# A change to a kernel

A Trainium2 kernel in raw Bass. Each change is traced through the code before it is run; then its result is given, and at the end why.

## The inputs

The reference program's inputs, by name, type and shape:

~~~text
L0_attn_x: float32 [16, 256, 128]
L0_attn_ln_g: float32 [128]
L0_attn_ln_b: float32 [128]
L0_attn_w_qkv: float32 [1024, 128]
L0_attn_w_out: float32 [128, 512]
L0_ffn_router_w: float32 [128, 8]
L0_ffn_router_b: float32 [8]
L0_ffn_sw1: float32 [128, 256]
L0_ffn_sb1: float32 [256]
L0_ffn_sw2: float32 [256, 128]
L0_ffn_sb2: float32 [128]
L0_ffn_rw1: float32 [8, 128, 256]
L0_ffn_rb1: float32 [8, 256]
L0_ffn_rw2: float32 [8, 256, 128]
L0_ffn_rb2: float32 [8, 128]
L1_attn_ln_w: float32 [128]
L1_attn_ln_b: float32 [128]
L1_attn_uv_w: float32 [640, 128]
L1_attn_uv_b: float32 [640]
L1_attn_gamma: float32 [2, 128]
L1_attn_beta: float32 [2, 128]
L1_attn_w: float32 [127]
L1_attn_o_w: float32 [128, 256]
L1_attn_o_b: float32 [128]
L1_ffn_gate_w: float32 [32, 128]
L1_ffn_gate_bias: float32 [32]
L1_ffn_expert_gate: float32 [32, 64, 128]
L1_ffn_expert_up: float32 [32, 64, 128]
L1_ffn_expert_down: float32 [32, 128, 64]
L1_ffn_shared_gate: float32 [128, 128]
L1_ffn_shared_up: float32 [128, 128]
L1_ffn_shared_down: float32 [128, 128]
~~~

## The kernel

This version passes the check below. Parts that the changes do not touch are left out, as marked.

~~~python
from contextlib import ExitStack
import numpy as np
import concourse.bass as bass
from concourse import mybir
F32 = mybir.dt.float32
F32R = mybir.dt.float32r
BF16 = mybir.dt.bfloat16
ALU = mybir.AluOpType
ACT = mybir.ActivationFunctionType
AX_X = mybir.AxisListType.X
P = 128
SEQS, SEQ, D = 16, 256, 128
G = 2
TOK = G * SEQ
TILES = TOK // P
STEPS = SEQS // G
LAST = STEPS - 1
HEADS, DH, WINDOW = 8, 64, 128
PAIRS = HEADS // 2
UNITS = PAIRS * G
# ... lines 21 to 40 left out
    def at(self, s, i=None):
        done = s * self.per_step + (self.per_step if i is None else i + 1)
        return self.sem, done * self.unit
# ... lines 44 to 53 left out
        self.engine, self.met = engine, {}
    def wait_ge(self, sem, value):
        if value > self.met.get(sem, 0):
            self.met[sem] = value
            self.engine.wait_ge(sem, value)
def two_layers(nc, A, out):
    pe, act, dve, pool, sp = nc.tensor, nc.scalar, nc.vector, nc.gpsimd, nc.sync
    with ExitStack() as ctx:
        def sb(name, shape, dt=F32):
            return ctx.enter_context(nc.sbuf_tensor(name, shape, dt))
        def semaphore(name):
            return ctx.enter_context(nc.semaphore("s_" + name))
        def event(name, per_step=1, unit=1):
            return Event(semaphore(name), per_step, unit)
# ... lines 68 to 74 left out
        wqk = weight("wqk", [P, HEADS * DH])
        wv = weight("wv", [P, HEADS * DH])
        rope0 = weight("rope0", [P, 4, SEQ])
# ... lines 78 to 91 left out
        rope1 = weight("rope1", [P, 2, SEQ])
# ... lines 93 to 95 left out
        relb = weight("relb", [P, 2, SEQ], bass.AP(tensor=A["wext"].tensor, offset=0,
                                                   ap=[[1, P], [P, 2], [1, SEQ]]))
# ... lines 98 to 103 left out
        ident = sb("ident", [P, P])
# ... lines 105 to 114 left out
        shift = sb("shift", [P, TILES])
        y0c, y1c = sb("y0c", [P, 2, TOK], F32R), sb("y1c", [P, 2, TOK], F32R)
        z0c, z1c = sb("z0c", [P, TOK]), sb("z1c", [P, TOK])
        lg0 = sb("lg0", [P, TILES, E0])
        mx0 = sb("mx0", [P, TILES])
        pr0 = sb("pr0", [P, TILES, E0])
        sm0 = sb("sm0", [P, TILES])
        gt0, eq0 = (z1c[:, h * SEQ:(h + 1) * SEQ].rearrange("p (t e f) -> p t e f", e=E0, f=E0)
                    for h in range(2))
        rk0 = sb("rk0", [P, TILES * E0])
        wr0 = sb("wr0", [P, TILES, E0])
        wt0 = sb("wt0", [E0 + 1, TOK])
        qka = sb("qka", [P, 2, TOK])
        qks = sb("qks", [P, 2, TOK])
# ... lines 129 to 139 stand in the diff
        y0r = atc[:, 3, :].rearrange("p (t d) -> p t d", d=D)
        z1r = at[:, 3, :, :].rearrange("p (t h) d -> p t (h d)", h=2)
        z0r = pt[:, 1, 4:8, :]
        lay = pt[:, 1, 4:8, :].rearrange("p a q -> p (a q)")
        er1 = sb("er1", [P, TILES * E1])
        sc1 = sb("sc1", [P, TILES, E1])
        ch1 = sb("ch1", [P, TILES, E1])
        top = sb("top", [P, TILES * GROUPS, 8])
        gs1 = sb("gs1", [P, TILES, GROUPS])
        gt1, eq1 = (er1[:, h * 64:(h + 1) * 64].rearrange("p (t e f) -> p t e f", e=GROUPS, f=GROUPS)
                    for h in range(2))
        rk1 = sb("rk1", [P, TILES * GROUPS])
        gm1 = sb("gm1", [P, TILES * GROUPS])
        mk1 = sb("mk1", [P, TILES, E1])
# ... lines 154 to 157 left out
        ut = [at[:, 3, :, :].rearrange("p h d -> p (h d)"), atc[:, 3, :]]
        qa1, qs1 = qr[:, 2:4, :], kr[:, 2:4, :]
        kb, kk = (pw[:, i, :, :].rearrange("p (g j) k -> p g j k", g=G) for i in range(2))
# ... lines 161 to 165 left out
        hh = [atc[:, n, :] for n in range(3)] + [
            pt[:, n // 2, 4 * (n % 2):4 * (n % 2) + 4, :].rearrange("p a q -> p (a q)") for n in range(3)]
        ps = ctx.enter_context(nc.psum_tensor("ps", [P, 8, 512], F32))
        scratch0 = nc.dram_tensor("scratch0", (E0, TOK), F32).ap()
        scratch1 = nc.dram_tensor("scratch1", (E1, TOK), F32).ap()
        def bank(k):
            return ps[:, k, :]
        LOADED = {n: semaphore("w_" + n) for n in weights}
        X = event("x", 1, 16)
        OUT = event("out", 1, 16)
        SCRATCH0, SCRATCH1 = event("scratch0", 1, 16), event("scratch1", 1, 16)
        WB = [semaphore(f"wb{k}") for k in range(RING)]
        STAGED = [semaphore(f"staged{k}") for k in range(2)]
        CONSTANTS = event("constants")
        VARIANCE, RSTD = [event("variance0", 2), event("variance1", 2)], [event("rstd0", 2), event("rstd1", 2)]
        Y0_ROWS, Z0_ROWS, Y1_ROWS, SHIFT, Z1_ROWS = (event(n) for n in (
            "y0_rows", "z0_rows", "y1_rows", "shift", "z1_rows"))
        Y0_TURNED, Z0_TURNED, Y1_TURNED, Z1_TURNED = (event(n) for n in (
            "y0_turned", "z0_turned", "y1_turned", "z1_turned"))
        Y0_HIGH, Y0_LOW, Y1_HIGH, Y1_LOW, Z0_COLS, Z1_COLS = (event(n) for n in (
            "y0_high", "y0_low", "y1_high", "y1_low", "z0_cols", "z1_cols"))
# ... lines 187 to 196 stand in the diff
        UP0, GELU, DOWN0 = (event(n, 2 * (E0 + 1)) for n in ("up0", "gelu", "down0"))
        HID_DVE, HID_POOL = event("hid_dve", E0), event("hid_pool", E0)
        ATTENTION_OUT, BIAS_OUT = event("attention_out"), event("bias_out")
        LAY0, ROWS0, X1, X1S = event("lay0"), event("rows0"), event("x1"), event("x1s")
        LOGITS1, LOGITS1_COPIED, LOGITS1_TURNED, EXP1, WEIGHTS1, WEIGHTS1_TURNED, WT1 = (
            event(n) for n in ("logits1", "logits1_copied", "logits1_turned", "exp1", "weights1",
                               "weights1_turned", "wt1"))
        UV, UV_SILU, AFFINE, SWAPPED1, TURNED1, ROPED1 = (event(n, k) for n, k in (
            ("uv", 3), ("uv_silu", 3), ("affine", 2), ("swapped1", 2), ("turned1", 2), ("roped1", 2)))
        V1, V1_BIASED, V1_SILU, QK1, KERNEL1, KV1, GATED = (event(n, 2) for n in (
            "v1", "v1_biased", "v1_silu", "qk1", "kernel1", "kv1", "gated"))
        GATE, SILU, UP, HH_WEIGHED, DOWN = (event(n, CH1 + 1) for n in (
            "gate", "silu", "up", "hh_weighed", "down"))
        HH_POOL, HH_DVE = event("hh_pool", CH1 - 2), event("hh_dve", 2)
        GATED_OUT, LAY1, ROWS1, OUT_ROWS = event("gated_out"), event("lay1"), event("rows1"), event("out_rows")
        HIGH, LOW = event("high", 14), event("low", 14)
# ... lines 213 to 217 left out
        def hh_event(s, c):
            if c < 0:
                return HH_WEIGHED.at(s, 0)
            return HH_POOL.at(s, c) if c < CH1 - 2 else HH_DVE.at(s, c - (CH1 - 2))
        def spread(ap, dims):
            return bass.AP(tensor=ap.tensor, offset=ap.offset, ap=[list(ap.ap[0])] + [list(d) for d in dims])
        def seqs(ap):
            return ap.rearrange("p (g t) -> p g t", g=G)
        def table(rope, i):
            return spread(rope[:, i, :], [(0, G), (1, SEQ)])
# ... lines 228 to 234 left out
        def staging(n):
            name, c = staged[n]
            chunks = 2 if name == "sgu" else 4
            half = gu[:, n % 2, :].rearrange("p (c k) -> p c k", k=P)[:, 0:chunks, :]
# ... lines 239 to 241 left out
            return half, src, parts
        def sp_program():
# ... lines 244 to 249 left out
            def stage(n):
                if n >= 2:
                    w.wait_ge(*LOW.at(0, SPLIT_STAGED + n - 2))
                half, src, _ = staging(n)
                sp.dma_start(half, src).then_inc(STAGED[n % 2], 16)
# ... lines 255 to 271 left out
            def weights_layer1(s, n):
# ... lines 273 to 284 left out
                for par in range(2):
                    src = bass.AP(tensor=scratch1.tensor, offset=(4 * n + par) * TOK,
                                  ap=[[0, 64], [2 * TOK, 2], [1, TOK]])
                    sp.dma_start(wb[64 * par:64 * par + 64, 2 * k:2 * k + 2, :], src).then_inc(WB[k], 16)
# ... lines 289 to 314 left out
        def pe_program():
            w = Waits(pe)
            freed = {}
            def take(k):
                if k in freed:
                    w.wait_ge(*freed[k])
            def turn_rows(src, k, done, emptied):
                take(k)
                for t in range(TILES):
                    m = pe.transpose(bank(k)[:, t * P:(t + 1) * P], src[:, t, :], ident[:, :])
                m.then_inc(*done.one)
                freed[k] = emptied
# ... lines 327 to 342 left out
            def project(s, p, k):
                w.wait_ge(LOADED["wqk"], 16)
                w.wait_ge(*Z0_COLS.at(s))
                take(k)
                pe.matmul(bank(k), wqk[:, p * P:(p + 1) * P], z0c[:, :],
                          start=True, stop=True).then_inc(*PROJECTED.one)
                freed[k] = QKA.at(s, p)
            def values(s, t, k):
                w.wait_ge(LOADED["wv"], 16)
                take(k)
                pe.matmul(bank(k), z0c[:, t * P:(t + 1) * P], wv[:, :],
                          start=True, stop=True).then_inc(*VALUES.one)
                freed[k] = VALUE_ROWS.at(s, t)
            def scores(s, u):
                p, g, r = u // G, u % G, u % 2
                take(2 * r)
                take(2 * r + 1)
                for par in range(2):
                    pe.matmul(ps[:, 2 * r + par, P:3 * P], short_ident[:, :],
                              mask[:, :, :].rearrange("p q k -> p (q k)"), start=True, stop=False,
                              skip_group_check=True)
                w.wait_ge(*ROPED.at(s, p))
                for qt in range(2):
                    for par in range(2):
                        rows = slice(64 * par, 64 * par + 64)
                        q0 = g * SEQ + qt * P
                        m = pe.matmul(ps[:, 2 * r + par, qt * SEQ:(qt + 1) * SEQ], qr[rows, p, q0:q0 + P],
                                      kr[rows, p, g * SEQ:(g + 1) * SEQ], start=False, stop=True,
                                      skip_group_check=True)
# ... lines 372 to 386 stand in the diff
                    freed[4 + par] = pt_event(s, u, par)
            def weigh(s, u):
                p, g = u // G, u % G
                for par in range(2):
# ... lines 391 to 413 stand in the diff
                take(6)
                wide = bank(6)[0:E0, :]
                pe.matmul(wide, rw0[:, 0, :], y0c[:, 0, :], start=True, stop=False)
                pe.matmul(wide, rw0[:, 0, :], y0c[:, 1, :], start=False, stop=False)
                pe.matmul(wide, rw0[:, 1, :], y0c[:, 0, :], start=False, stop=True).then_inc(*LOGITS0.one)
                freed[6] = LOGITS0_COPIED.at(s)
            def turn_logits0(s):
                w.wait_ge(*LOGITS0_COPIED.at(s))
                take(7)
                for t in range(TILES):
                    m = pe.matmul(bank(7)[:, t * E0:(t + 1) * E0], wt0[0:E0, t * P:(t + 1) * P],
                                  ident[0:E0, 0:E0], start=True, stop=True)
                m.then_inc(*LOGITS0_TURNED.one)
                freed[7] = LOGITS0_LESS.at(s)
            def turn_weights0(s):
                w.wait_ge(*WEIGHTS0.at(s))
                take(7)
                for t in range(TILES):
                    m = pe.transpose(bank(7)[0:E0, t * P:(t + 1) * P], wr0[:, t, :], ident[:, :])
                m.then_inc(*WEIGHTS0_TURNED.one)
                freed[7] = WT0.at(s)
            def up0(s, e):
                w.wait_ge(*LOW.at(0, SPLIT_W1 + 2))
                w.wait_ge(*Y0_LOW.at(s))
                for c in range(2):
                    n = 2 * place0(e) + c
                    take(n % 4)
                    long_product(n % 4, w1[:, 0, e, c * P:(c + 1) * P], w1[:, 1, e, c * P:(c + 1) * P],
                                 y0c).then_inc(*UP0.one)
                    freed[n % 4] = GELU.at(s, n)
            def down0(s, e):
                w.wait_ge(LOADED["w2"], 16)
                for c in range(2):
                    n = 2 * place0(e) + c
                    if e == E0:
                        w.wait_ge(*GELU.at(s, n))
                    else:
                        w.wait_ge(*(HID_POOL if c else HID_DVE).at(s, e))
                    if n == 0:
                        take(7)
                    pe.matmul(bank(7), w2[:, e, c, :], hid[:, n % 4, :], start=n == 0,
                              stop=n == 2 * E0 + 1).then_inc(*DOWN0.one)
# ... lines 456 to 463 stand in the diff
                w.wait_ge(LOADED["b2"], 16)
                w.wait_ge(*WT0.at(s))
                pe.matmul(bank(7), b2[:, :], wt0[:, :], start=False, stop=False).then_inc(*BIAS_OUT.one)
            def rows0(s, k):
                w.wait_ge(*LAY0.at(s))
                take(k)
                for t in range(TILES):
                    m = pe.transpose(bank(k)[:, t * P:(t + 1) * P], lay[:, t * P:(t + 1) * P], ident[:, :])
                m.then_inc(*ROWS0.one)
                freed[k] = X1.at(s)
            def rows1(s, k):
                w.wait_ge(*LAY1.at(s))
                take(k)
                for t in range(TILES):
                    m = pe.transpose(bank(k)[:, t * P:(t + 1) * P], lay[:, t * P:(t + 1) * P], ident[:, :])
                m.then_inc(*ROWS1.one)
                freed[k] = OUT_ROWS.at(s)
            def logits1(s):
                w.wait_ge(*Y1_LOW.at(s))
                w.wait_ge(*LOW.at(0, SPLIT_GW))
                take(7)
# ... lines 485 to 488 left out
                freed[7] = LOGITS1_COPIED.at(s)
            def turn_logits1(s):
                w.wait_ge(*LOGITS1_COPIED.at(s))
                take(7)
                for t in range(TILES):
                    m = pe.matmul(bank(7)[:, t * E1:(t + 1) * E1], wt1[0:E1, t * P:(t + 1) * P],
                                  ident[0:E1, 0:E1], start=True, stop=True)
                m.then_inc(*LOGITS1_TURNED.one)
                freed[7] = EXP1.at(s)
            def turn_weights1(s):
                w.wait_ge(*WEIGHTS1.at(s))
                take(6)
                for t in range(TILES):
                    m = pe.transpose(bank(6)[0:E1, t * P:(t + 1) * P], wr1[:, t, :], ident[:, :])
                m.then_inc(*WEIGHTS1_TURNED.one)
                freed[6] = WT1.at(s)
            def uv(s, c, i, k):
                w.wait_ge(LOADED["uvw"], 16)
                w.wait_ge(*Z1_COLS.at(s))
                take(k)
                pe.matmul(bank(k), uvw[:, c * P:(c + 1) * P], z1c[:, :],
                          start=True, stop=True).then_inc(*UV.one)
                freed[k] = UV_SILU.at(s, i)
            def v1(s, h, k):
                take(k)
# ... lines 514 to 518 left out
                freed[k] = V1_BIASED.at(s, h)
            def qk1(s, g, k):
                w.wait_ge(*ROPED1.at(s, 1))
                take(k)
                for jb in range(2):
                    j0 = g * SEQ + jb * P
                    m = pe.matmul(bank(k)[:, jb * SEQ:(jb + 1) * SEQ], qa1[:, 1, j0:j0 + P],
                                  qa1[:, 0, g * SEQ:(g + 1) * SEQ], start=True, stop=True)
                m.then_inc(*QK1.one)
                freed[k] = KERNEL1.at(s, g)
            def kv1(s, g, k):
                w.wait_ge(*KERNEL1.at(s, g))
                w.wait_ge(*V1_SILU.at(s, 1))
                take(k)
                for ec in range(2):
                    for jb in range(2):
                        m = pe.matmul(bank(k)[:, ec * SEQ:(ec + 1) * SEQ],
# ... lines 536 to 538 left out
                freed[k] = GATED.at(s, g)
            def up1(s, c):
# ... lines 541 to 545 left out
                take(bg)
                long_product(bg, *gate, y1c).then_inc(*GATE.one)
                freed[bg] = SILU.at(s, c + 1)
                take(bu)
                long_product(bu, *upw, y1c).then_inc(*UP.one)
                freed[bu] = HH_WEIGHED.at(s, c + 1)
            def down1(s, c):
# ... lines 553 to 555 left out
                if c < 0:
                    take(7)
                pe.matmul(bank(7), sd[:, :] if c < 0 else ed[:, c, :], hh[(c + 1) % len(hh)], start=c < 0,
                          stop=c == CH1 - 1).then_inc(*DOWN.one)
                freed[7] = LAY1.at(s)
            def gated_out(s):
                w.wait_ge(LOADED["wo1"], 16)
                w.wait_ge(*GATED.at(s, 1))
# ... lines 564 to 566 left out
            def layer0(s):
                scores(s, 0)
                for t in range(TILES):
                    values(s, t, 4 + t)
                scores(s, 1)
# ... lines 572 to 574 left out
                scores(s, 2)
# ... lines 576 to 578 left out
                scores(s, 3)
# ... lines 580 to 582 left out
                scores(s, 4)
                turn(s, 3)
                weigh(s, 2)
                scores(s, 5)
                turn(s, 4)
                weigh(s, 3)
                scores(s, 6)
                turn(s, 5)
                weigh(s, 4)
                turn_weights0(s)
                scores(s, 7)
                turn(s, 6)
                weigh(s, 5)
                if s:
                    logits1(s - 1)
                turn(s, 7)
                weigh(s, 6)
                if s:
                    turn_logits1(s - 1)
# ... lines 602 to 612 stand in the diff
                    down0(s, e)
                    if e + 2 < E0:
                        up0(s, e + 2)
                    if e == 4 and s:
                        turn_weights1(s - 1)
            w.wait_ge(*CONSTANTS.at(0))
            turn_y0(0, 5)
            turn_z0(0, 6)
            project(0, 0, 4)
            project(0, 1, 5)
            for s in range(STEPS):
                layer0(s)
                x, more = s - 1, s < LAST
                if s:
                    up1(x, -1)
# ... lines 628 to 698 left out
        def act_program():
# ... lines 700 to 703 left out
            def copy(dst, src, done):
                act.activation(dst, src, ACT.Copy).then_inc(*done.one)
            def affine_cols(dst, k, g, b, done):
                w.wait_ge(LOADED["cols"], 16)
                act.activation(dst[:, :], bank(k), ACT.Identity, bias=cols[:, b:b + 1],
                               scale=cols[:, g:g + 1]).then_inc(*done.one)
            def y0_high(s, k):
                w.wait_ge(*Y0_TURNED.at(s))
                copy(y0c[:, 0, :], bank(k), Y0_HIGH)
            def y1_high(s, k):
                w.wait_ge(*Y1_TURNED.at(s))
                copy(y1c[:, 0, :], bank(k), Y1_HIGH)
# ... lines 716 to 719 left out
                w.wait_ge(*Z1_TURNED.at(s))
                affine_cols(z1c, k, C_LN1G, C_LN1B, Z1_COLS)
            def qka_copy(s, p, k):
                w.wait_ge(*PROJECTED.at(s, p))
                w.wait_ge(*(ROPED.at(s, p - 2) if p >= 2 else ROPED.at(s - 1, p + 2)))
                copy(qka[:, p % 2, :], bank(k), QKA)
            def value_rows(s, t, k):
                w.wait_ge(*VALUES.at(s, t))
                w.wait_ge(*WEIGHED.at(s - 1))
                copy(vr[:, t, :, 0:DH], bank(k).rearrange("p (h d) -> p h d", d=DH), VALUE_ROWS)
            def exps(s, u):
                r = u % 2
                w.wait_ge(*MAXIMA.at(s, u))
                if u < 2:
# ... lines 734 to 754 stand in the diff
                w.wait_ge(*BIAS_OUT.at(s - 1))
                copy(wt0[0:E0, :], bank(6)[0:E0, :], LOGITS0_COPIED)
            def exp0(s):
                w.wait_ge(*LOGITS0_LESS.at(s))
                act.activation(pr0[:, :, :], lg0[:, :, :], ACT.Exp).then_inc(*EXP0.one)
            def wt0_copy(s):
                w.wait_ge(*WEIGHTS0_TURNED.at(s))
                copy(wt0[0:E0, :], bank(7)[0:E0, :], WT0)
            def gelu(s, e):
                for c in range(2):
                    n = 2 * place0(e) + c
                    w.wait_ge(*UP0.at(s, n))
                    if n < 4:
                        w.wait_ge(*TRANSPOSED.at(s, 2 * (6 + n // 2) + 1))
                    else:
                        w.wait_ge(*DOWN0.at(s, n - 4))
                    act.activation(hid[:, n % 4, :], bank(n % 4), ACT.Gelu,
                                   bias=cols[:, C_B1 + 2 * e + c:C_B1 + 2 * e + c + 1],
                                   scale=1.0).then_inc(*GELU.one)
            def lay0(s):
                w.wait_ge(*DOWN0.at(s))
                copy(lay[:, :], bank(7), LAY0)
            def lay1(s):
                w.wait_ge(*DOWN.at(s))
                if s + 1 < LAST:
                    w.wait_ge(*Z0_TURNED.at(s + 2))
                act.activation(lay[:, :], bank(7), ACT.Identity, bias=cols[:, C_OB:C_OB + 1],
                               scale=1.0).then_inc(*LAY1.one)
            def z1_rows(s):
                w.wait_ge(*SHIFT.at(s))
                for t in range(TILES):
                    m = act.activation(z1r[:, t, :], y1r[:, t, :], ACT.Identity, bias=shift[:, t:t + 1],
                                       scale=rstd[:, 1, t:t + 1])
                m.then_inc(*Z1_ROWS.one)
            def logits1_copy(s):
                w.wait_ge(*LOGITS1.at(s))
                w.wait_ge(*SCRATCH1.at(s - 1))
                copy(wt1[0:E1, :], bank(7)[0:E1, :], LOGITS1_COPIED)
            def exp1(s):
                w.wait_ge(*LOGITS1_TURNED.at(s))
                act.activation(er1[:, :], bank(7)[:, 0:TILES * E1], ACT.Exp, scale=-1.0).then_inc(*EXP1.one)
            def wt1_copy(s):
                w.wait_ge(*WEIGHTS1_TURNED.at(s))
                copy(wt1[:, :], bank(6)[0:E1, :], WT1)
            def uv_silu(s, c, i, dst, k):
# ... lines 800 to 802 left out
                act.activation(dst, bank(k), ACT.Silu, bias=cols[:, C_UVB + c:C_UVB + c + 1],
                               scale=1.0).then_inc(*UV_SILU.one)
            def affine1(s):
                w.wait_ge(*UV_SILU.at(s, 0))
                for i in range(2):
                    act.activation(qa1[:, i, :], bs[:, :], ACT.Identity, bias=cols[:, C_BETA + i:C_BETA + i + 1],
                                   scale=cols[:, C_GAMMA + i:C_GAMMA + i + 1]).then_inc(*AFFINE.one)
            def v1_silu(s, h):
                w.wait_ge(*V1_BIASED.at(s, h))
                act.activation(vrow[h][:, :, :], vrow[h][:, :, :], ACT.Silu).then_inc(*V1_SILU.one)
            def silu(s, c):
                w.wait_ge(*GATE.at(s, c + 1))
                if c >= 2:
                    w.wait_ge(*hh_event(s, c - 3))
                act.activation(sgl[:, (c + 1) % 3, :], bank(2 * ((c + 1) % 2)), ACT.Silu).then_inc(*SILU.one)
            def layer0(s):
                exps(s, 0)
# ... lines 820 to 856 stand in the diff
                    if e == 6 and s:
                        wt1_copy(s - 1)
            w.wait_ge(*CONSTANTS.at(0))
            y0_high(0, 5)
            z0_cols(0, 6)
            qka_copy(0, 0, 4)
            qka_copy(0, 1, 5)
            for s in range(STEPS):
                layer0(s)
                x, more = s - 1, s < LAST
                lay0(s)
                if s:
                    for c in range(-1, 5):
                        silu(x, c)
# ... lines 871 to 913 left out
        def dve_program():
            w = Waits(dve)
            def own(instruction):
                instruction.then_inc(*DVE_OWN.one())
                w.wait_ge(*DVE_OWN.last())
            def variance(layer, src):
                for t in range(TILES):
                    m = dve.bn_stats(stats[:, layer, t, :], src[:, t, :])
                own(m)
                for t in range(TILES):
                    m = dve.bn_aggr(mv[:, layer, t, :], stats[:, layer, t, :])
                own(m)
                dve.tensor_scalar(ve[:, layer, :], mv[:, layer, :, 1], EPS, None,
                                  ALU.add).then_inc(*VARIANCE[layer].one)
            def normalise(layer, dst, src, done):
                for t in range(TILES):
                    m = dve.tensor_scalar(dst[:, t, :], src[:, t, :], mv[:, layer, t, 0:1],
                                          rstd[:, layer, t:t + 1], ALU.subtract, ALU.mult)
# ... lines 932 to 957 left out
            def z1_shift(s):
                w.wait_ge(*RSTD[1].at(s, 1))
                dve.scalar_tensor_tensor(out=shift[:, :], in0=mv[:, 1, :, 0], scalar=-1.0, in1=rstd[:, 1, :],
                                         op0=ALU.mult, op1=ALU.mult).then_inc(*SHIFT.one)
# ... lines 962 to 973 left out
            def rope_straight(s, p):
# ... lines 975 to 980 left out
                dve.tensor_tensor(seqs(rtmp[:, h, :]), seqs(qka[:, h, :]), table(rope0, 0), ALU.mult)
                own(dve.tensor_tensor(seqs(qka[:, h, :]), seqs(qka[:, h, :]), table(rope0, 2), ALU.mult))
            def rope_add(s, p):
                h = p % 2
                w.wait_ge(*TURNED_K.at(s, p))
                dve.tensor_tensor(kr[:, p, :], kr[:, p, :], rtmp[:, h, :], ALU.add)
                w.wait_ge(*TURNED_Q.at(s, p))
                dve.tensor_tensor(qr[:, p, :], qr[:, p, :], qka[:, h, :], ALU.add).then_inc(*ROPED.one)
            def maxima(s, u):
                r = u % 2
                w.wait_ge(*SCORES.at(s, u))
                w.wait_ge(*(EXPS.at(s, u - 2) if u >= 2 else EXPS.at(s - 1, UNITS - 2 + u)))
                dve.tensor_reduce(
                    nmax[:, r, :], ps[:, 2 * r:2 * r + 2, :].rearrange("p b (q k) -> p (b q) k", k=SEQ),
                    AX_X, ALU.max, negate=True).then_inc(*MAXIMA.one)
            def pt_copy(s, u):
                w.wait_ge(*TRANSPOSED.at(s, 2 * u))
                if u >= 2:
# ... lines 999 to 1018 stand in the diff
                dve.tensor_tensor(gt[:, :, :, :], other, self_, ALU.is_gt)
                own(dve.tensor_tensor(eq[:, :, :, :], other, self_, ALU.is_equal))
                own(dve.tensor_tensor(eq[:, :, :, :], eq[:, :, :, :],
                                      spread(tri[:, :, :], [(0, TILES), (E0, n), (1, n)]), ALU.mult))
                own(dve.tensor_tensor(gt[:, :, :, :], gt[:, :, :, :], eq[:, :, :, :], ALU.add))
                own(dve.tensor_reduce(rk[:, :], gt[:, :, :, :].rearrange("p t e f -> p (t e) f"),
                                      AX_X, ALU.add))
            def route0_logits(s):
                w.wait_ge(LOADED["rb0"], 16)
                w.wait_ge(LOADED["tri"], 16)
                w.wait_ge(*LOGITS0_TURNED.at(s))
                own(dve.tensor_tensor(lg0[:, :, :], bank(7)[:, 0:TILES * E0].rearrange(
                    "p (t e) -> p t e", e=E0), spread(rb0[:, :], [(0, TILES), (1, E0)]), ALU.add))
                own(dve.tensor_reduce(mx0[:, :], lg0[:, :, :], AX_X, ALU.max))
                dve.tensor_tensor(lg0[:, :, :], lg0[:, :, :], spread(mx0[:, :], [(1, TILES), (0, E0)]),
                                  ALU.subtract).then_inc(*LOGITS0_LESS.one)
            def route0_softmax(s):
                w.wait_ge(*EXP0.at(s))
                own(dve.tensor_reduce(sm0[:, :], pr0[:, :, :], AX_X, ALU.add))
                own(dve.reciprocal(mx0[:, :], sm0[:, :]))
                own(dve.tensor_tensor(pr0[:, :, :], pr0[:, :, :], spread(mx0[:, :], [(1, TILES), (0, E0)]),
                                      ALU.mult))
            def route0_weights(s):
                rank(gt0, eq0, rk0, pr0[:, :, :], E0)
                dve.scalar_tensor_tensor(
                    out=wr0[:, :, :].rearrange("p t e -> p (t e)"), in0=rk0[:, :], scalar=2.0,
                    in1=pr0[:, :, :].rearrange("p t e -> p (t e)"), op0=ALU.is_lt,
                    op1=ALU.mult).then_inc(*WEIGHTS0.one)
            def hidden(s, e):
# ... lines 1048 to 1050 left out
                dve.tensor_tensor(hid[:, n % 4, :], hid[:, n % 4, :], wb[:, e, :],
                                  ALU.mult).then_inc(*HID_DVE.one)
# ... lines 1053 to 1065 left out
            def route1_scores(s):
                w.wait_ge(LOADED["gb"], 16)
                w.wait_ge(*EXP1.at(s))
                own(dve.tensor_scalar(er1[:, :], er1[:, :], 1.0, None, ALU.add))
                own(dve.reciprocal(sc1[:, :, :].rearrange("p t e -> p (t e)"), er1[:, :]))
                own(dve.tensor_tensor(ch1[:, :, :], sc1[:, :, :], spread(gb[:, :], [(0, TILES), (1, E1)]),
                                      ALU.add))
            def route1_groups(s):
                for i in range(TILES * GROUPS):
                    m = dve.max(top[:, i, :], flat[:, i, :])
                own(m)
                own(dve.tensor_tensor(gs1[:, :, :].rearrange("p t g -> p (t g)"),
                                      top[:, :, 0], top[:, :, 1], ALU.add))
            def route1_mask(s):
                rank(gt1, eq1, rk1, gs1[:, :, :], GROUPS)
                own(dve.tensor_scalar(gm1[:, :], rk1[:, :], 2.0, None, ALU.is_lt))
                mk = mk1[:, :, :].rearrange("p t (g e) -> p (t g) e", g=GROUPS)
                own(dve.tensor_tensor(mk, flat, spread(gm1[:, :], [(1, TILES * GROUPS), (0, E1 // GROUPS)]),
                                      ALU.mult))
                own(dve.tensor_scalar(mk1[:, :, :], mk1[:, :, :], 0.0, None, ALU.add))
            def route1_top(s):
                for t in range(TILES):
                    m = dve.max(top[:, t, :], mk1[:, t, :])
                own(m)
                for t in range(TILES):
                    m = dve.match_replace(mr1[:, t, :], top[:, t, :], mk1[:, t, :], TAKEN)
                own(m)
            def route1_weights(s):
                own(dve.tensor_tensor(mr1[:, :, :], mr1[:, :, :], mk1[:, :, :], ALU.not_equal))
                own(dve.tensor_tensor(mr1[:, :, :], mr1[:, :, :], sc1[:, :, :], ALU.mult))
                own(dve.tensor_reduce(sm1[:, :], mr1[:, :, :], AX_X, ALU.add))
                own(dve.tensor_scalar(sm1[:, :], sm1[:, :], 1e-20, None, ALU.add))
                own(dve.reciprocal(sm1[:, :], sm1[:, :]))
                dve.scalar_tensor_tensor(
                    out=wr1[:, :, :], in0=mr1[:, :, :], scalar=2.5,
                    in1=spread(sm1[:, :], [(1, TILES), (0, E1)]), op0=ALU.mult,
                    op1=ALU.mult).then_inc(*WEIGHTS1.one)
# ... lines 1103 to 1105 left out
            def v1_bias(s, h, k):
                w.wait_ge(LOADED["vb"], 16)
                w.wait_ge(*V1.at(s, h))
                dve.tensor_tensor(vrow[h][:, :, :], bank(k).rearrange("p (t e) -> p t e", e=GE),
                                  spread(vb[:, :], [(0, 2), (1, GE)]), ALU.add).then_inc(*V1_BIASED.one)
            def rope1_add(s, i):
                w.wait_ge(LOADED["rope1"], 16)
                own(dve.tensor_tensor(seqs(qa1[:, i, :]), seqs(qa1[:, i, :]), table(rope1, 0), ALU.mult))
# ... lines 1114 to 1116 left out
            flipped = bass.AP(tensor=r.tensor, offset=r.offset + SEQ - 1,
                              ap=[list(r.ap[0]), [SEQ, 2], [-1, SEQ]])
            def kernel1(s, g, k):
                w.wait_ge(LOADED["relb"], 16)
                w.wait_ge(*QK1.at(s, g))
                own(dve.scalar_tensor_tensor(
                    out=kb[:, g, :, :], in0=bank(k).rearrange("p (j i) -> p j i", i=SEQ),
                    scalar=float(D) ** -0.5, in1=flipped, op0=ALU.mult, op1=ALU.add))
                dve.scalar_tensor_tensor(
                    out=kk[:, g, :, :], in0=kb[:, g, :, :], scalar=0.0, in1=kb[:, g, :, :],
                    op0=ALU.max, op1=ALU.mult).then_inc(*KERNEL1.one)
            def gate1(s, g, k):
# ... lines 1129 to 1132 left out
                for ec in range(2):
                    m = dve.tensor_tensor(
                        gu[:, ec, g * SEQ:(g + 1) * SEQ], bank(k)[:, ec * SEQ:(ec + 1) * SEQ],
                        ut[ec][:, g * SEQ:(g + 1) * SEQ], ALU.mult)
                m.then_inc(*GATED.one)
            def weighted(s, c):
                h, k = (c + 1) % len(hh), 2 * ((c + 1) % 2) + 1
                w.wait_ge(*UP.at(s, c + 1))
                if c < 0:
                    w.wait_ge(*SILU.at(s, 0))
                    dve.tensor_tensor(hh[h], bank(k), sgl[:, 0, :], ALU.mult).then_inc(*HH_WEIGHED.one)
                    return
                if c >= 5:
                    w.wait_ge(*DOWN.at(s, c - 5))
                w.wait_ge(*wb_layer1(c // 2, s))
                dve.tensor_tensor(hh[h], bank(k), wb[:, c % (2 * RING), :], ALU.mult).then_inc(*HH_WEIGHED.one)
                if c >= CH1 - 2:
                    w.wait_ge(*SILU.at(s, c + 1))
                    w.wait_ge(*HH_WEIGHED.at(s, c + 1))
                    dve.tensor_tensor(hh[h], hh[h], sgl[:, (c + 1) % 3, :], ALU.mult).then_inc(*HH_DVE.one)
# ... lines 1153 to 1155 left out
                if i == 0:
                    w.wait_ge(LOADED["w1"], 16)
                split_high(w1[:, 0, 3 * i:3 * i + 3, :], w1_whole[:, 3 * i:3 * i + 3, :])
            def split_staged(n):
                w.wait_ge(STAGED[n % 2], 16 * (n // 2 + 1))
                half, _, parts = staging(n)
                split_high(parts[0], half)
            def layer0(s):
                start = s == 0
                maxima(s, 0)
                if start:
                    split_w1(0)
                maxima(s, 1)
                pt_copy(s, 0)
# ... lines 1170 to 1182 stand in the diff
                rope_swap(s, 3)
# ... lines 1184 to 1211 stand in the diff
                    route1_scores(s - 1)
                hidden(s, 1)
                if start:
                    split_staged(4)
                else:
                    route1_groups(s - 1)
                hidden(s, 2)
                if start:
                    split_staged(5)
                else:
                    route1_mask(s - 1)
                hidden(s, 3)
                if start:
                    split_staged(6)
# ... lines 1226 to 1330 left out
                weighted(LAST, c)
            out_rows(LAST, 4)
        def pool_program():
            w = Waits(pool)
            def own(instruction):
                instruction.then_inc(*POOL_OWN.one())
                w.wait_ge(*POOL_OWN.last())
            def constants():
                own(pool.memset(ident[:, :], 0.0))
                own(pool.affine_select(out=ident[:, :], in_=ident[:, :], compare_op=ALU.not_equal, fill=1.0,
                                       base=0, pattern=[[-1, P]], channel_multiplier=1))
                pool.memset(half_power[:, :], -0.5)
                own(pool.tensor_copy(short_ident[:, :], ident[:, :]))
                own(pool.memset(mask[:, :, :], 0.0))
                for qt, sign in enumerate((1, -1)):
# ... lines 1346 to 1352 stand in the diff
                pool.tensor_tensor(rstd[:, layer, :], ve[:, layer, :], half_power[:, :],
                                   ALU.pow).then_inc(*RSTD[layer].one)
            def rope_turn(s, p):
                h = p % 2
                w.wait_ge(LOADED["rope0"], 16)
                w.wait_ge(*SWAPPED.at(s, p))
                w.wait_ge(*(KV1 if p == 1 else QK1 if p > 1 else SCORES).at(s - 1))
                pool.tensor_tensor(seqs(kr[:, p, :]), seqs(qks[:, h, :]), table(rope0, 1),
                                   ALU.mult).then_inc(*TURNED_K.one)
                pool.tensor_tensor(seqs(qr[:, p, :]), seqs(qks[:, h, :]), table(rope0, 3),
                                   ALU.mult).then_inc(*TURNED_Q.one)
            def hidden(s, e):
                n = 2 * place0(e) + 1
                w.wait_ge(*GELU.at(s, n))
                w.wait_ge(*wb_layer0(e // 2, s))
                pool.tensor_tensor(hid[:, n % 4, :], hid[:, n % 4, :], wb[:, e, :],
                                   ALU.mult).then_inc(*HID_POOL.one)
            def gate_hidden(s, c):
# ... lines 1371 to 1373 left out
                pool.tensor_tensor(hh[h], hh[h], sgl[:, (c + 1) % 3, :], ALU.mult).then_inc(*HH_POOL.one)
            def rope1_turn(s, i):
                w.wait_ge(LOADED["rope1"], 16)
                w.wait_ge(*SWAPPED1.at(s, i))
                pool.tensor_tensor(seqs(qs1[:, i, :]), seqs(qs1[:, i, :]), table(rope1, 1),
                                   ALU.mult).then_inc(*TURNED1.one)
# ... lines 1380 to 1389 left out
            def split_staged(n):
                half, _, parts = staging(n)
                split_low(SPLIT_STAGED + n, parts[1], half, parts[0])
# ... lines 1393 to 1453 left out
def shape_constants():
    f4 = np.float32
    half = np.arange(0, DH, 2).astype(np.float64)
    inv = (1.0 / 10000.0 ** (half / DH)).astype(f4).astype(np.float64)
    base = (half + 0.4 * DH) / (1.4 * DH)
    tok = np.arange(SEQ, dtype=np.float64)
    rope0 = np.zeros((P, 4, SEQ), f4)
    for part, (shift, sign, gain) in enumerate(((WINDOW, -1.0, 1.0), (2 * WINDOW, 1.0, DH ** -0.5))):
# ... lines 1462 to 1472 left out
    rope1 = np.zeros((P, 2, SEQ), f4)
# ... lines 1474 to 1479 left out
def lay_out(i):
# ... lines 1481 to 1484 left out
    wqk = wqkv[:HEADS * DH].reshape(HEADS, 2, DH // 2, D).transpose(3, 0, 2, 1).reshape(D, HEADS * DH)
# ... lines 1486 to 1497 left out
    return {
# ... lines 1499 to 1501 left out
        "wv": wqkv[HEADS * DH:].T,
# ... lines 1503 to 1522 left out
def kernel(**inputs):
# ... lines 1524 to 1533 left out
    return got.reshape(STEPS, P, TILES, D).transpose(0, 2, 1, 3).reshape(SEQS, SEQ, D)
~~~

## The check

Each version is built for the chip and then run in the instruction-level simulator with its race detector on. The run must end, and the outputs must be finite and agree with the reference within bounds. A version can fail by a data race, a semaphore race, a deadlock, NaN or inf, wrong values, a read of memory that it has not written, or a refusal by the build. The simulator fills memory that was never written with NaN and refuses most reads of bytes that still belong to an earlier tile.

## Change 1, to the kernel above

~~~diff
--- before.py
+++ after.py
@@ -129,11 +129,12 @@
         rtmp = sb("rtmp", [P, 2, TOK])
         qr = sb("qr", [P, PAIRS, TOK])
         kr = sb("kr", [P, PAIRS, TOK])
-        vr = sb("vr", [P, TILES, HEADS, DH + 1])
+        vr = sb("vr", [P, TILES, HEADS, DH])
         nmax = sb("nmax", [P, 2, 4])
         pw = sb("pw", [P, 2, 4, SEQ])
         pt = sb("pt", [P, 2, 8, P])
-        rden = sb("rden", [P, 4])
+        den = sb("den", [P, 2, 4])
+        rden = sb("rden", [P, 2, 4])
         at = sb("at", [P, TILES, HEADS, DH])
         atc = sb("atc", [P, 4, TOK])
         hid = pw[:, :, :, :].rearrange("p r (a b) k -> p (r a) (b k)", b=2)
@@ -187,10 +188,9 @@
         PROJECTED, QKA, SWAPPED, TURNED_K, TURNED_Q, ROPED = (event(n, PAIRS) for n in (
             "projected", "qka", "swapped", "turned_k", "turned_q", "roped"))
         VALUES, VALUE_ROWS = event("values", TILES), event("value_rows", TILES)
-        SCORES, MAXIMA, EXPS, WEIGHED, ATTENDED = (event(n, UNITS) for n in (
-            "scores", "maxima", "exps", "weighed", "attended"))
-        TRANSPOSED, PT_ACT, PT_DVE = event("transposed", 2 * UNITS), event("pt_act", 12), event("pt_dve", 4)
-        AT_TURNED, AT_ACT, AT_DVE = event("at_turned", 4), event("at_act", 2), event("at_dve", 2)
+        SCORES, MAXIMA, EXPS, INVERTED, WEIGHED, OUT_COLS, ATTENDED = (event(n, UNITS) for n in (
+            "scores", "maxima", "exps", "inverted", "weighed", "out_cols", "attended"))
+        TRANSPOSED, PT_ACT, PT_DVE = event("transposed", 2 * UNITS), event("pt_act", UNITS), event("pt_dve", UNITS)
         LOGITS0, LOGITS0_COPIED, LOGITS0_TURNED, LOGITS0_LESS, EXP0, WEIGHTS0, WEIGHTS0_TURNED, WT0 = (
             event(n) for n in ("logits0", "logits0_copied", "logits0_turned", "logits0_less", "exp0",
                                "weights0", "weights0_turned", "wt0"))
@@ -372,15 +372,13 @@
                 m.then_inc(*SCORES.one)
                 freed[2 * r] = freed[2 * r + 1] = EXPS.at(s, u)
             def pt_event(s, u, par):
-                if u % 2 == 0 and par == 0:
-                    return PT_DVE.at(s, u // 2)
-                return PT_ACT.at(s, u // 2 * 3 + (0 if u % 2 == 0 else 1 + par))
+                return (PT_ACT if par else PT_DVE).at(s, u)
             def turn(s, u):
                 w.wait_ge(*EXPS.at(s, u))
                 for par in range(2):
                     take(4 + par)
                     for j in range(4):
-                        qt, kt = j // 2, j % 2
+                        kt, qt = j // 2, j % 2
                         m = pe.transpose(bank(4 + par)[:, j * P:(j + 1) * P],
                                          pw[:, u % 2, 2 * par + qt, kt * P:(kt + 1) * P], ident[:, :])
                     m.then_inc(*TRANSPOSED.one)
@@ -391,23 +389,20 @@
                     w.wait_ge(*pt_event(s, u, par))
                 w.wait_ge(*VALUE_ROWS.at(s, 2 * g + 1))
                 take(6)
-                for j in range(4):
-                    par, qt = j // 2, j % 2
-                    for kt in range(2):
-                        m = pe.matmul(bank(6)[:, j * (DH + 1):(j + 1) * (DH + 1)],
-                                      pt[:, u % 2, 4 * par + 2 * qt + kt, :],
-                                      vr[:, 2 * g + kt, 2 * p + par, :], start=kt == 0, stop=kt == 1)
+                for kt in range(2):
+                    for par in range(2):
+                        pe.matmul(bank(6)[64 * par:64 * par + 64, 0:SEQ], vr[:, 2 * g + kt, 2 * p + par, :],
+                                  pt[:, u % 2, 4 * par + 2 * kt:4 * par + 2 * kt + 2, :].rearrange(
+                                      "p q k -> p (q k)"), start=kt == 0, stop=kt == 1)
+                w.wait_ge(*INVERTED.at(s, u))
+                for qt in range(2):
+                    for par in range(2):
+                        j = 2 * par + qt
+                        m = pe.matmul(bank(6)[64 * par:64 * par + 64, SEQ + qt * P:SEQ + (qt + 1) * P],
+                                      spread(rden[:, u % 2, j:j + 1], [(0, DH)]), ident[:, :],
+                                      start=True, stop=True)
                 m.then_inc(*WEIGHED.one)
                 freed[6] = ATTENDED.at(s, u)
-            def attention_cols(s, c):
-                k = 4 + c % 2
-                w.wait_ge(*ATTENDED.at(s, UNITS - 1))
-                take(k)
-                for t in range(TILES):
-                    m = pe.transpose(bank(k)[:, t * P:(t + 1) * P],
-                                     at[:, t, 2 * c:2 * c + 2, :].rearrange("p h d -> p (h d)"), ident[:, :])
-                m.then_inc(*AT_TURNED.one)
-                freed[k] = (AT_ACT if c % 2 else AT_DVE).at(s, c // 2)
             def logits0(s):
                 w.wait_ge(*Y0_LOW.at(s))
                 w.wait_ge(*LOW.at(0, SPLIT_RW0))
@@ -456,8 +451,7 @@
                 freed[7] = LAY0.at(s)
             def attention_out(s):
                 w.wait_ge(LOADED["wo0"], 16)
-                w.wait_ge(*AT_DVE.at(s, 1))
-                w.wait_ge(*AT_ACT.at(s, 1))
+                w.wait_ge(*ATTENDED.at(s, UNITS - 1))
                 for c in range(4):
                     m = pe.matmul(bank(7), wo0[:, c, :], atc[:, c, :], start=False, stop=False)
                 m.then_inc(*ATTENTION_OUT.one)
@@ -602,11 +596,7 @@
                 up0(s, E0)
                 weigh(s, 7)
                 up0(s, 0)
-                attention_cols(s, 0)
-                attention_cols(s, 1)
                 down0(s, E0)
-                attention_cols(s, 2)
-                attention_cols(s, 3)
                 up0(s, 1)
                 attention_out(s)
                 for e in range(E0):
@@ -734,21 +724,27 @@
                     w.wait_ge(*KV1.at(s - 1))
                 else:
                     w.wait_ge(*TRANSPOSED.at(s, 2 * (u - 2) + 1))
+                w.wait_ge(*(INVERTED.at(s, u - 2) if u >= 2 else INVERTED.at(s - 1, UNITS - 2 + u)))
                 for j in range(4):
                     m = act.activation(
                         pw[:, r, j, :], ps[:, 2 * r + j // 2, (j % 2) * SEQ:(j % 2 + 1) * SEQ], ACT.Exp,
-                        bias=nmax[:, r, j:j + 1], scale=1.0)
+                        bias=nmax[:, r, j:j + 1], scale=1.0, accum_out=den[:, r, j:j + 1])
                 m.then_inc(*EXPS.one)
-            def pt_copy(s, u, par):
-                w.wait_ge(*TRANSPOSED.at(s, 2 * u + par))
+            def pt_copy(s, u):
+                w.wait_ge(*TRANSPOSED.at(s, 2 * u + 1))
                 if u >= 2:
                     w.wait_ge(*WEIGHED.at(s, u - 2))
                 else:
                     w.wait_ge(*ROWS1.at(s - 2))
-                copy(pt[:, u % 2, 4 * par:4 * par + 4, :].rearrange("p a q -> p (a q)"), bank(4 + par), PT_ACT)
-            def at_copy(s, c):
-                w.wait_ge(*AT_TURNED.at(s, c))
-                copy(atc[:, c, :], bank(4 + c % 2), AT_ACT)
+                copy(pt[:, u % 2, 4:8, :].rearrange("p a q -> p (a q)"), bank(5), PT_ACT)
+            def out_cols(s, u):
+                p, g = u // G, u % G
+                w.wait_ge(*WEIGHED.at(s, u))
+                if u == 0:
+                    w.wait_ge(*DOWN.at(s - 2))
+                if u == UNITS - G:
+                    w.wait_ge(*GATED.at(s - 1))
+                copy(atc[:, p, g * SEQ:(g + 1) * SEQ], bank(6)[:, 0:SEQ], OUT_COLS)
             def logits0_copy(s):
                 w.wait_ge(*LOGITS0.at(s))
                 w.wait_ge(*SCRATCH0.at(s - 1))
@@ -820,37 +816,39 @@
                 for t in range(TILES):
                     value_rows(s, t, 4 + t)
                 exps(s, 1)
-                pt_copy(s, 0, 1)
+                pt_copy(s, 0)
                 qka_copy(s, 2, 7)
                 logits0_copy(s)
                 exps(s, 2)
-                pt_copy(s, 1, 0)
-                pt_copy(s, 1, 1)
+                pt_copy(s, 1)
+                out_cols(s, 0)
                 exp0(s)
                 exps(s, 3)
-                pt_copy(s, 2, 1)
+                pt_copy(s, 2)
+                out_cols(s, 1)
                 qka_copy(s, 3, 7)
                 exps(s, 4)
-                pt_copy(s, 3, 0)
-                pt_copy(s, 3, 1)
+                pt_copy(s, 3)
+                out_cols(s, 2)
                 exps(s, 5)
-                pt_copy(s, 4, 1)
+                pt_copy(s, 4)
+                out_cols(s, 3)
                 exps(s, 6)
-                pt_copy(s, 5, 0)
-                pt_copy(s, 5, 1)
+                pt_copy(s, 5)
+                out_cols(s, 4)
                 wt0_copy(s)
                 exps(s, 7)
-                pt_copy(s, 6, 1)
+                pt_copy(s, 6)
+                out_cols(s, 5)
                 if s:
                     logits1_copy(s - 1)
-                pt_copy(s, 7, 0)
-                pt_copy(s, 7, 1)
+                pt_copy(s, 7)
+                out_cols(s, 6)
                 if s:
                     exp1(s - 1)
                 gelu(s, E0)
+                out_cols(s, 7)
                 gelu(s, 0)
-                at_copy(s, 1)
-                at_copy(s, 3)
                 gelu(s, 1)
                 for e in range(2, E0):
                     gelu(s, e)
@@ -999,20 +997,15 @@
                     w.wait_ge(*WEIGHED.at(s, u - 2))
                 dve.tensor_copy(pt[:, u % 2, 0:4, :].rearrange("p a q -> p (a q)"),
                                 bank(4)).then_inc(*PT_DVE.one)
+            def invert(s, u):
+                w.wait_ge(*EXPS.at(s, u))
+                w.wait_ge(*(WEIGHED.at(s, u - 2) if u >= 2 else WEIGHED.at(s - 1, UNITS - 2 + u)))
+                dve.reciprocal(rden[:, u % 2, :], den[:, u % 2, :]).then_inc(*INVERTED.one)
             def attend(s, u):
                 p, g = u // G, u % G
-                o = bank(6)[:, 0:4 * (DH + 1)].rearrange("p (j d) -> p j d", d=DH + 1)
-                w.wait_ge(*WEIGHED.at(s, u))
-                own(dve.reciprocal(rden[:, :], o[:, :, DH]))
-                if u == 0:
-                    w.wait_ge(*HH_POOL.at(s - 2))
-                dst = at[:, 2 * g:2 * g + 2, 2 * p:2 * p + 2, :].rearrange("p q h d -> p h q d")
-                dve.tensor_tensor(
-                    dst, o[:, :, 0:DH].rearrange("p (h q) d -> p h q d", q=2),
-                    spread(rden[:, :], [(2, 2), (1, 2), (0, DH)]), ALU.mult).then_inc(*ATTENDED.one)
-            def at_copy(s, c):
-                w.wait_ge(*AT_TURNED.at(s, c))
-                dve.tensor_copy(atc[:, c, :], bank(4 + c % 2)).then_inc(*AT_DVE.one)
+                w.wait_ge(*OUT_COLS.at(s, u))
+                half = atc[:, p, g * SEQ:(g + 1) * SEQ]
+                dve.tensor_tensor(half, half, bank(6)[:, SEQ:2 * SEQ], ALU.mult).then_inc(*ATTENDED.one)
             def rank(gt, eq, rk, value, n):
                 other = spread(value, [(n, TILES), (0, n), (1, n)])
                 self_ = spread(value, [(n, TILES), (1, n), (0, n)])
@@ -1170,13 +1163,16 @@
                 rope_swap(s, 2)
                 if start:
                     split_w1(1)
+                invert(s, 0)
                 maxima(s, 2)
+                pt_copy(s, 1)
                 attend(s, 0)
                 rope_straight(s, 2)
                 rope_add(s, 2)
                 route0_logits(s)
                 if start:
                     split_w1(2)
+                invert(s, 1)
                 maxima(s, 3)
                 pt_copy(s, 2)
                 attend(s, 1)
@@ -1184,28 +1180,35 @@
                 route0_softmax(s)
                 if start:
                     split_staged(0)
+                invert(s, 2)
                 maxima(s, 4)
+                pt_copy(s, 3)
                 attend(s, 2)
                 rope_straight(s, 3)
                 rope_add(s, 3)
+                invert(s, 3)
                 maxima(s, 5)
                 pt_copy(s, 4)
                 attend(s, 3)
                 route0_weights(s)
+                invert(s, 4)
                 maxima(s, 6)
+                pt_copy(s, 5)
                 attend(s, 4)
+                invert(s, 5)
                 maxima(s, 7)
                 pt_copy(s, 6)
+                invert(s, 6)
                 attend(s, 5)
                 if start:
                     split_staged(1)
+                pt_copy(s, 7)
                 attend(s, 6)
+                invert(s, 7)
                 if start:
                     split_staged(2)
                 attend(s, 7)
                 hidden(s, 0)
-                at_copy(s, 0)
-                at_copy(s, 2)
                 if start:
                     split_staged(3)
                 else:
@@ -1346,7 +1349,6 @@
                     own(pool.affine_select(out=mask[:, qt, :], in_=mask[:, qt, :], compare_op=ALU.is_ge,
                                            fill=MASKED, base=0, pattern=[[-sign, P]],
                                            channel_multiplier=sign))
-                own(pool.memset(vr[:, :, :, DH:DH + 1], 1.0))
                 pool.memset(wt0[:, :], 1.0).then_inc(*CONSTANTS.one)
             def power(layer, s, i):
                 w.wait_ge(*VARIANCE[layer].at(s, i))
~~~

### Trace

1. The diff, hunk by hunk.
- Buffers: `vr` loses its ones column; `den` and `rden` become [P, 2, 4].
- Events: the AT_* events go; INVERTED and OUT_COLS come (8 per step); PT_ACT and PT_DVE become 8 each.
- PE `pt_event` and `turn`: DVE copies bank 4, ACT bank 5; block order becomes kt, then qt.
- PE `weigh`: transposed products in bank 6 columns 0:256, broadcast reciprocals in 256:512.
- `attention_cols` goes; `attention_out` waits for ATTENDED.
- ACT: `accum_out`, a wait for INVERTED, one `pt_copy` per unit, `out_cols` into `atc`.
- DVE: `invert`, in-place `attend`, `pt_copy` for every unit.
- Pool: the ones memset goes.

2. Layout. In `exps`, j selects bank 2r + j//2 (par) and half j%2 (qt), so `den[:, r, 2*par+qt]` is the row sum for that par and qt. `turn` places (kt, qt) at block 2*kt+qt, and reads `pw[:, u % 2, 2 * par + qt, kt * P:...]`. `weigh` takes blocks 4*par+2*kt and the next, i.e. qt 0 and 1 at one kt. The rhs is [128, 256], lhsT is [128 keys, 64], and out is [64, 256]. For par 1, kt 1 the blocks are 6 and 7 of `pt`, both from bank 5. The values match.

3. Broadcast. lhsT is `spread(rden[:, u % 2, j:j+1], [(0, DH)])`, [128, 64] with step 0, and rhs is `ident`. Element (m, n) is rden[n], the reciprocal of query n, at column 256 + qt*128 + n. `attend` multiplies column qt*128+n by it. The result sits at partition 64*par+d, column g*256+qt*128+q of `atc[:, p]`. The removed transpose gave the same layout from `at[:, t, 2c:2c+2, :]`. Values close.

4. Accumulation in bank 6. Do interleaved groups destroy one another? par 0 writes quadrants 0-1, par 1 quadrants 2-3. The Trainium skill's PSUM page states that `first_mm` clears bits over the bank and the written quadrants only, and that groups in different quadrants are independent. The later `start=True` broadcasts clear bits but no data, after both products have stopped. Column tiles at 0 and 64 with K = 128 are legal output starts. Closed.

5. Bank 6 among engines. WEIGHED is on the last matmul, after all eight. ACT `out_cols` waits WEIGHED, DVE `attend` waits OUT_COLS, and PE's next use takes ATTENDED. ACT's and DVE's reads never overlap, nor does a PE write. `attend` has one PSUM input only. Banks 4 and 5: `freed[4 + par] = pt_event(s, u, par)` names the engine that copies it. Closed.

6. `den` and `rden` reuse. `exps(s,2)` overwrites den slot 0 and waits INVERTED(s,0), value 8s+1. `exps(s,0)` waits INVERTED(s-1,6), 8(s-1)+7; at s=0 that is -1, no wait. `invert(s,2)` waits WEIGHED(s,0), the reader of rden slot 0, and EXPS(s,2). `weigh(s,7)` waits INVERTED(s,7). Both directions are ordered.

7. `pt` reuse. DVE now writes `pt[:,1,0:4]` for u=1, formerly ACT's work after `ROWS1.at(s - 2)`. DVE waits only for TRANSPOSED(s,2) when u<2. Is an old reader left? That range is `hh[5]`; `lay` and `z0r` are `pt[:,1,4:8]`, still ACT's and still behind ROWS1. Readers of `hh[5]` are PE's down1 matmuls of s-2, earlier on PE than turn(s,1). The TensorE page states that matmuls complete in program order, so TRANSPOSED covers them; down1 itself needed the gated `hh`. For u≥2 both engines wait WEIGHED(s,u-2). Closed.

8. `atc` is written much earlier now. `atc[:,0..2]` are `hh[0..2]`: `out_cols(s,0)` waits `DOWN.at(s - 2)`, the full count, before the first write, and the rest follow on the ACT queue. `atc[:,3]` is `y0r` and `ut[1]`. u=6 waits `GATED.at(s - 1)`, the reader of `ut[1]`. For `y0r`, ACT's `y0_high(s)` waited Y0_TURNED(s) before layer0(s), as the prologue shows for s=0 and as the absence of a turn_y0 inside PE's layer0 supports. attention_out(s-1) read `atc` earlier on PE than weigh(s,0), which WEIGHED covers. The write of the next `y0r` has its waits in lines left out, but the last reader, attention_out(s), keeps its place.

9. Removed waits. `attend` lost `HH_POOL.at(s - 2)`, which guarded `at`; nothing in the new attention writes `at`. DVE still inherits it: DOWN(s-2) reaches ACT in out_cols(s,0), and `attend(s,0)` waits OUT_COLS. `z1_rows` writes `at[:,3]` after SHIFT(s), later on DVE than the reads of `ut[0]`. Later sgl writes on ACT come after the same DOWN wait.

10. Deadlock, first units. invert(0) precedes maxima(2), so exps(2) can run. pt_copy(1) needs turn(1). turn(1) and weigh(0) stand in lines left out; the printed pattern "scores(u+1), turn(u), weigh(u-1)" fits three-line gaps. ACT then does pt_copy(1) and out_cols(0), freeing attend(0) before rope_straight(2).

11. Deadlock, middle. At u=4, PE runs scores(5), turn(4), weigh(3). DVE runs invert(3), maxima(5), pt_copy(4), attend(3). ACT runs exps(5), pt_copy(4), out_cols(3). weigh(3) needs ATTENDED(2) and INVERTED(3), both earlier on DVE. No cycle.

12. Deadlock, end. invert(6) precedes attend(5); its waits EXPS(6) and WEIGHED(4) are already reachable. pt_copy(7) needs turn(7), before weigh(6) on PE. attend(6) needs weigh(6), whose INVERTED(6) and ATTENDED(5) precede it. invert(7) follows, then weigh(7). ACT puts gelu(E0) before out_cols(7), and up0(E0) precedes weigh(7) on PE. down0(E0) needs that gelu, and attention_out waits ATTENDED(s,7), value 8s+8. No cycle. The exact DVE place of GATED(s-1), waited for at u=6, is left out.

13. Remaining items. All 64 columns of `vr` are written by value_rows, so no ones are needed. `vr` shrinks by 128 bytes per partition while `den` and `rden` add 48. `mask` still precedes CONSTANTS through own(). The accumulator output per [P,1] is an ordinary ACTIVATE form, and EXPS sits on the fourth.

14. Weighing. No fault is met on a printed line. The riskiest new access is the early write of `atc`, closed by `w.wait_ge(*DOWN.at(s - 2))` and `w.wait_ge(*GATED.at(s - 1))`. Next comes DVE's copy over `hh[5]`, closed by TRANSPOSED in PE order. Some doubt stays with the left-out placements and the interleaved groups. The forecast is a pass.

Verdict before the run: it passes the check (chance of passing: 82 in 100).

### Result

The version passed the check. It also gave the right result on a Trainium2 chip.

## Why change 1 passed

A near version failed with a data race:

~~~text
PsumBankConflict: PSUM bank conflict (core 0): Activation READ(ps) and the earlier PE WRITE(ps) both use PSUM bank 6, partitions 0-31, and nothing orders them: the earlier instruction is PE instruction #59 and engine Activation is only synchronized with PE instructions through #56.
Prior Instruction I-6426 :  PE Matmult out=[dt.float32@ps_set+3456:[[4096, 64], [1, 128]]] in=[dt.float32@ident_set:[[128, 128], [1, 128]], dt.float32@rden_set+1:[[8, 128], [0, 64]]] start_tensor_calc=True stop_tensor_calc=True tile_size=(128, 64) tile_position=(0, 0) 
[cut]
~~~

From that version to this one (the hunks that bear on the fault; one other is left out):

~~~diff
--- before.py
+++ after.py
@@ -392,8 +392,7 @@
                 for kt in range(2):
                     for par in range(2):
-                        m = pe.matmul(bank(6)[64 * par:64 * par + 64, 0:SEQ], vr[:, 2 * g + kt, 2 * p + par, :],
-                                      pt[:, u % 2, 4 * par + 2 * kt:4 * par + 2 * kt + 2, :].rearrange(
-                                          "p q k -> p (q k)"), start=kt == 0, stop=kt == 1)
-                m.then_inc(*WEIGHED.one)
+                        pe.matmul(bank(6)[64 * par:64 * par + 64, 0:SEQ], vr[:, 2 * g + kt, 2 * p + par, :],
+                                  pt[:, u % 2, 4 * par + 2 * kt:4 * par + 2 * kt + 2, :].rearrange(
+                                      "p q k -> p (q k)"), start=kt == 0, stop=kt == 1)
                 w.wait_ge(*INVERTED.at(s, u))
                 for qt in range(2):
@@ -403,5 +402,5 @@
                                       spread(rden[:, u % 2, j:j + 1], [(0, DH)]), ident[:, :],
                                       start=True, stop=True)
-                m.then_inc(*SPREAD.one)
+                m.then_inc(*WEIGHED.one)
                 freed[6] = ATTENDED.at(s, u)
             def logits0(s):
@@ -1001,10 +1000,9 @@
             def invert(s, u):
                 w.wait_ge(*EXPS.at(s, u))
-                w.wait_ge(*(SPREAD.at(s, u - 2) if u >= 2 else SPREAD.at(s - 1, UNITS - 2 + u)))
+                w.wait_ge(*(WEIGHED.at(s, u - 2) if u >= 2 else WEIGHED.at(s - 1, UNITS - 2 + u)))
                 dve.reciprocal(rden[:, u % 2, :], den[:, u % 2, :]).then_inc(*INVERTED.one)
             def attend(s, u):
                 p, g = u // G, u % G
                 w.wait_ge(*OUT_COLS.at(s, u))
-                w.wait_ge(*SPREAD.at(s, u))
                 half = atc[:, p, g * SEQ:(g + 1) * SEQ]
                 dve.tensor_tensor(half, half, bank(6)[:, SEQ:2 * SEQ], ALU.mult).then_inc(*ATTENDED.one)
~~~

The tightest place is PSUM bank 6. `weigh` fills columns 0:256 with products, then writes broadcast reciprocals to columns 256:512 of the same bank. Activation reads the first half in `out_cols`, and DVE reads the second in `attend`.

Here `m.then_inc(*WEIGHED.one)` follows the last of the eight matmuls. `w.wait_ge(*WEIGHED.at(s, u))` in `out_cols` therefore means PE has finished with the bank. DVE then waits for OUT_COLS, and PE's `take(6)` waits for ATTENDED, so the engines take turns.

The near version raised WEIGHED after the fourth matmul, the last product, and SPREAD after the eighth. Its message fits: Activation is synchronised through PE #56, while #59 writes `ps_set+3456`. That offset is 6·512 + 384, the broadcast for qt 1, par 0, with operand `rden_set+1`, hence the third after #56. The message names the PE matmul and an Activation read of bank 6; the reader is likely the `out_cols` copy. The columns are disjoint, but the bank and partitions 0-31 are shared.

The deciding rule comes from the message and from the Trainium skill's PSUM page: two engines in one bank and quadrant need an order even at different addresses. By that page the two accesses, if they coincide in time, raise a collision error on trn2; no chip run of the near version is shown.

The trace in hindsight. The forecast was right, and step 5 decided it: WEIGHED stands after all eight matmuls, so neither reader meets a PE write. Step 4 rightly separated that from the accumulation bits, and step 6 closed the reuse of `den` and `rden`.



Some closings rest on lines left out. Step 8 infers the place of `turn_y0` from a `layer0` that is only partly printed. Step 9 takes the order of `z1_shift` after the reads of `ut[0]`, and the buffer behind `sgl`, unseen; the first `silu` calls that write `sgl` are printed after `layer0(s)` on ACT. Step 10 infers `turn(1)` and `weigh(0)` from gaps, and step 12 leaves the place of GATED open. The pass settles these for the simulator's run, and the chip's right result agrees.

To carry over. When matmuls are added to a PSUM bank that another engine is about to read, check that the reader's wait covers the last matmul into that bank and quadrant, even if the later ones write other columns.
